# A change to a kernel

A Trainium2 kernel in raw Bass. Each change is traced through the code before it is run; then its result is given, and at the end why.

## The inputs

From the reference program:

~~~python
kernel_name = 'mk_seq_preln_d1_jaxref_r8_549cf1'
_drawn_inputs = setup_inputs
def setup_inputs(seed: int=0):
    np.random.seed(seed)
    _w = jnp.asarray
    def _L0_attn_setup():
        import jax, jax.numpy as jnp
        import numpy as np
        EPS = 1e-05
        HEADS = 16
        DIM_HEAD = 64
        SCALE = DIM_HEAD ** (-0.5)
        def _layernorm(x, g, b):
            mu = jnp.mean(x, axis=-1, keepdims=True)
            var = jnp.var(x, axis=-1, keepdims=True)
            return (x - mu) * jax.lax.rsqrt(var + EPS) * g + b
        key = jax.random.key(seed)
        ks = jax.random.split(key, 4)
        b, n, dim = (2, 256, 128)
        inner = HEADS * DIM_HEAD
        x = jax.random.normal(ks[0], (b, n, dim), dtype=jnp.float32)
        Wq = jax.random.normal(ks[1], (dim, inner), dtype=jnp.float32) * dim ** (-0.5)
        Wkv = jax.random.normal(ks[2], (dim, 2 * DIM_HEAD), dtype=jnp.float32) * dim ** (-0.5)
        Wo = jax.random.normal(ks[3], (inner, dim), dtype=jnp.float32) * inner ** (-0.5)
        return {'x': x, 'ln1_g': jnp.ones((dim,), jnp.float32), 'ln1_b': jnp.zeros((dim,), jnp.float32), 'Wq': Wq, 'Wkv': Wkv, 'Wo': Wo, 'ln2_g': jnp.ones((dim,), jnp.float32), 'ln2_b': jnp.zeros((dim,), jnp.float32)}
    _L0_attn_in = _L0_attn_setup()
    def _L0_ffn_setup():
        import jax, jax.numpy as jnp
        import numpy as np
        H = 128
        F = 512
        E = 8
        TOP_K = 2
        B, S = (1, 256)
        key = jax.random.key(seed)
        k0, k1, k2, k3 = jax.random.split(key, 4)
        hidden_states = jax.random.normal(k0, (B, S, H), dtype=jnp.float32)
        gate_w = jax.random.normal(k1, (E, H), dtype=jnp.float32) * 0.02
        gate_up_w = jax.random.normal(k2, (E, 2 * F, H), dtype=jnp.float32) * 0.02
        down_w = jax.random.normal(k3, (E, H, F), dtype=jnp.float32) * 0.02
        return {'hidden_states': hidden_states, 'gate_w': gate_w, 'gate_up_w': gate_up_w, 'down_w': down_w}
    _L0_ffn_in = _L0_ffn_setup()
    _d = {'L0_attn_x': _L0_attn_in['x'], 'L0_attn_ln1_g': _L0_attn_in['ln1_g'], 'L0_attn_ln1_b': _L0_attn_in['ln1_b'], 'L0_attn_Wq': _L0_attn_in['Wq'], 'L0_attn_Wkv': _L0_attn_in['Wkv'], 'L0_attn_Wo': _L0_attn_in['Wo'], 'L0_attn_ln2_g': _L0_attn_in['ln2_g'], 'L0_attn_ln2_b': _L0_attn_in['ln2_b'], 'L0_ffn_gate_w': _L0_ffn_in['gate_w'], 'L0_ffn_gate_up_w': _L0_ffn_in['gate_up_w'], 'L0_ffn_down_w': _L0_ffn_in['down_w']}
    _x0 = _d['L0_attn_x']
    _d['L0_attn_x'] = jax.random.normal(jax.random.fold_in(jax.random.key(seed), 1), (4, 512, 128), dtype=_x0.dtype)
    del _x0
    return _d
def setup_inputs(seed=0):
    import zlib
    import numpy as np
    out = dict(_drawn_inputs(seed))
    spreads = {'L0_attn_ln1_g': (1.0, 0.2),
     'L0_attn_ln1_b': (0.0, 0.1),
     'L0_attn_ln2_g': (1.0, 0.2),
     'L0_attn_ln2_b': (0.0, 0.1)}
    factors = {'L0_ffn_gate_w': 8.0, 'L0_ffn_gate_up_w': 8.0, 'L0_ffn_down_w': 8.0}
    for name, (base, spread) in spreads.items():
        noise = np.random.default_rng([zlib.crc32(name.encode()), seed]).standard_normal(out[name].shape)
        drawn = base * np.exp(spread * noise) if base else spread * noise
        out[name] = jnp.asarray(drawn.astype(out[name].dtype))
    for name, factor in factors.items():
        out[name] = (out[name] * factor).astype(out[name].dtype)
    return out
~~~

## The kernel

This version passes the check below. Parts that the changes do not touch are left out, as marked.

~~~python
from contextlib import ExitStack
import concourse.bass as bass
from concourse import mybir
F32 = mybir.dt.float32
F32R = mybir.dt.float32r
ALU = mybir.AluOpType
ACT = mybir.ActivationFunctionType
AX_X = mybir.AxisListType.X
P = 128
HEADS = 16
DH = 64
EPS = 1e-5
UH = 8
# ... lines 14 to 20 stand in the diff
    slots, lead = UH * JT, MAX_LEAD
    placed = []
    def place(slot, order, kind, u, a):
        placed.append((slot, order, (kind, u, a)))
    for n, kind in enumerate(IN_STEPS):
        place(FIRST_V_AT if kind in ("V", "VC") else -1000 + n, 4, kind, 0, 0)
        for b in range(1, units // 2):
            place(2 * slots * (b - 1) + IN_AT[n] + (LATER if b == 1 else 0), 4, kind, b, 0)
    for n, kind in enumerate(AFTER_STEPS):
        for b in range(units // 2 - 1):
            at = AFTER_AT if b < units // 2 - 2 else LATE_AFTER_AT
            place(2 * slots * (b + 1) + at[n], 4, kind, b, 0)
    for pair in range(units * UP):
        u, p = divmod(pair, UP)
        at = (-30, -13, *FIRST_Q_AT)[pair] if pair < 4 else 8 * pair - 19 - lead
        place(at, 3, "Q", u, p)
        place(at + 1, 3, "QHI", u, p)
        place(at + 1, 4, "QLO", u, p)
# ... lines 39 to 48 stand in the diff
        after = slots * (u + 1)
        if u < units - 1:
            place(after + SUM_AT[0], 5, "SUM", u, 0)
            place(after + SUM_AT[1], 5, "SUM", u, 1)
            place(after + RECIP_AT[4], 5, "RSPLIT", u, 0)
            for c in range(UP):
                place(after + RECIP_AT[c], 5, "RECIP", u, c)
                place(after + NORM_AT[c], 5, "NORM", u, c)
                place(after + NORM_AT[c] + OUT_LAG, 5, "OUT", u, c)
        else:
            for half, start in enumerate((after + HALF_AT[0], after + HALF_AT[1])):
# ... lines 60 to 63 left out
                for c in range(2):
                    pair = 2 * half + c
                    place(start + 6 + c, 8, "NORM", u, pair)
                    place(max(start + 8 + c, after + HALF_AT[1]), 9, "OUT", u, pair)
    for b in range(units // 2 - 1):
        place(slots * units + XSPLIT_AT[b], 9, "XSPLIT", b, 0)
    place(slots * units - 16, 9, "WSPLIT", 0, 0)
    return [step for _, _, step in sorted(placed, key=lambda entry: entry[:2])]
MAX_LEAD = 6
IN_STEPS = ("STAT0", "APPLY0", "XT", "XL", "K", "KL", "V", "VC")
IN_AT = (5, 14, 18, 18, 21, 22, 25, 26)
# ... lines 75 to 85 stand in the diff
FIRST_SHIFT_AT = (-6, 2)
FIRST_V_AT = 5
LATER = 8
VECTOR_HEADS = (3, 5, 7)
def shifts(units):
    return [(0, 2), (2, 2)] + [(head, 4) for head in range(4, units * UH, 4)]
def expert_groups(experts, batches):
    last = batches - 1
    first = [(0, g) for g in range(last)] + [(1, g) for g in range(last - 1)]
    first += [(0, last), (1, last - 1), (1, last)]
    return first + [(e, g) for e in range(2, experts) for g in range(batches)]
AFTER_STEPS = ("YT", "YSTAT", "YADD", "XSTAT", "XNORM", "X3T", "LOGIT", "CHOOSE0", "CHOOSE1", "CHOOSE2",
               "CHOOSE3", "CHOOSE4", "ROWS")
def kernel_body(nc, x, ln1_g, ln1_b, wq, wkv, wo, ln2_g, ln2_b, gate_wT, gate_upT, downT,
                              eye, head_rows, sum_rows, low_parts, lower, out):
    NB, S, D = x.shape
    T = NB * S
    TPB = S // P
    E = gate_wT.shape[1]
    F = gate_upT.shape[2] // 2
    FC = F // P
    UNITS = NB * HEADS // UH
    PAIRS = HEADS // 2
    SCALE = float(DH) ** -0.5
    assert D == P and S == 4 * P and JT == TPB and UNITS == 2 * NB
    x_t = x.rearrange("b (t p) d -> b p t d", p=P)
    out_t = out.rearrange("b (t p) d -> b p t d", p=P)
    combine_rows = nc.dram_tensor("combine_rows", [E, T], F32).ap()
    LB = NB - 1
    steps = attention_schedule(UNITS)
    shift_heads = shifts(UNITS)
    first_heads = [head for head, _ in shift_heads]
    groups = expert_groups(E, NB)
    last_unit = UNITS - 1
    with ExitStack() as whole:
        def sb(stack, name, shape, dt=F32):
            return stack.enter_context(nc.sbuf_tensor(name, shape, dt))
        def ps(stack, name, shape):
            return stack.enter_context(nc.psum_tensor(name, shape, F32))
        def sem(name):
            return whole.enter_context(nc.semaphore(name))
        ident = sb(whole, "ident", [P, P])
# ... lines 128 to 147 left out
        eqs = sb(whole, "eqs", [P, TPB, E, E])
        cnt = sb(whole, "cnt", [P, TPB, E])
        comb = sb(whole, "comb", [P, TPB, E])
        combT = sb(whole, "combT", [E, S])
        wgu_raw = sb(whole, "wgu_raw", [P, 2, 2 * F])
        wdn_raw = sb(whole, "wdn_raw", [P, 2, FC, P])
        xh = sb(whole, "xh", [P, 2, S], F32R)
# ... lines 155 to 168 stand in the diff
        consts2_in = sem("consts2_in")
        ln_stats = sem("ln_stats")
        ln_rstd = sem("ln_rstd")
        dve_own = sem("dve_own")
        pool_own = sem("pool_own")
        y_ready = sem("y_ready")
        xn_ready = sem("xn_ready")
        y_turned = sem("y_turned")
        z_ready = sem("z_ready")
        y_normed = sem("y_normed")
        y_added = sem("y_added")
        x3_ready = sem("x3_ready")
        x3_turned = sem("x3_turned")
        x3T_ready = sem("x3T_ready")
        logit_mm = sem("logit_mm")
        logit_less = sem("logit_less")
        prob_exp = sem("prob_exp")
        comb_ready = sem("comb_ready")
        comb_turned = sem("comb_turned")
        combT_ready = sem("combT_ready")
        rows_out = sem("rows_out")
        gu_in = [sem(f"gu_in{n}") for n in range(2)]
        dn_in = [sem(f"dn_in{n}") for n in range(2)]
        cb_in = [sem(f"cb_in{n}") for n in range(4)]
        w_split = sem("w_split")
        x3h_ready = sem("x3h_ready")
        x3l_ready = sem("x3l_ready")
# ... lines 196 to 207 left out
        def ln_moments(dve, tile):
# ... lines 209 to 211 left out
            for t in range(TPB):
                last = nc.vector.bn_stats(stats[:, t, :], tile[:, t, :])
            link(dve, last)
            for t in range(TPB):
                last = nc.vector.bn_aggr(moments[:, t, :], stats[:, t, :])
            last.then_inc(ln_stats, 1)
        def ln_rsqrt(pool, twice=False):
            scale, add = (1.0 + EPS, EPS * EPS) if twice else (1.0, EPS)
# ... lines 220 to 226 left out
            nc.gpsimd.tensor_tensor(offset[:, :], neg_mean[:, :], rstd[:, :], ALU.mult).then_inc(ln_rstd, 1)
        def ln_apply(act, dst, src):
            count["ln"] += 1
            act.wait_ge(ln_rstd, count["ln"])
            for t in range(TPB):
                last = nc.scalar.activation(dst[:, t, :], src[:, t, :], ACT.Identity, bias=offset[:, t:t + 1],
# ... lines 233 to 237 left out
        def after_tensor(pe, kind, b, bank):
            if kind == "YT":
                pe.wait_ge(y_ready, b + 1)
                for t in range(TPB):
                    last = nc.tensor.transpose(bank[:, t * P:(t + 1) * P], yT[:, t * P:(t + 1) * P], ident[:, :])
                last.then_inc(y_turned, 1)
            if kind == "X3T":
                pe.wait_ge(x3_ready, b + 1)
                for t in range(TPB):
                    last = nc.tensor.transpose(bank[:, t * P:(t + 1) * P], x3[:, t, :], ident[:, :])
                last.then_inc(x3_turned, 1)
            if kind == "LOGIT":
# ... lines 250 to 252 left out
                for t in range(TPB):
                    last = nc.tensor.matmul(bank[:, t * E:(t + 1) * E], x3T[:, b * S + t * P:b * S + (t + 1) * P],
                                            gw[:, :], start=True, stop=True)
                last.then_inc(logit_mm, 1)
            if kind == "ROWS":
                pe.wait_ge(comb_ready, b + 1)
                for t in range(TPB):
                    last = nc.tensor.transpose(bank[0:E, t * P:(t + 1) * P], comb[:, t, :], ident[:, :])
                last.then_inc(comb_turned, 1)
        def after_scalar(act, kind, b, bank):
            if kind == "YT":
                act.wait_ge(y_turned, b + 1)
                nc.scalar.activation(z[:, :, :], bank[:, :].rearrange("p (t d) -> p t d", d=P),
                                     ACT.Copy).then_inc(z_ready, 1)
# ... lines 267 to 272 left out
            if kind == "X3T":
                act.wait_ge(x3_turned, b + 1)
                nc.scalar.activation(x3T[:, b * S:(b + 1) * S], bank[:, :], ACT.Copy).then_inc(x3T_ready, 1)
            if kind == "CHOOSE0":
                act.wait_ge(logit_less, b + 1)
                nc.scalar.activation(pr[:, :, :], pr[:, :, :], ACT.Exp).then_inc(prob_exp, 1)
            if kind == "ROWS":
# ... lines 280 to 282 left out
                nc.scalar.activation(combT[:, :], bank[0:E, :], ACT.Copy).then_inc(combT_ready, 1)
        def after_gpsimd(pool, kind, b):
            if kind in ("YSTAT", "XSTAT"):
                ln_rsqrt(pool)
            if kind == "YADD":
# ... lines 288 to 295 left out
                nc.gpsimd.tensor_tensor(tiles, tiles, z[:, :, :], ALU.add).then_inc(y_added, 1)
        def after_vector(dve, kind, b, bank):
# ... lines 298 to 304 left out
            if kind == "CHOOSE0":
# ... lines 306 to 308 left out
                nc.vector.tensor_tensor(pr[:, :, :], logits, most[:, :].unsqueeze(2).broadcast_to([P, TPB, E]),
                                        ALU.subtract).then_inc(logit_less, 1)
# ... lines 311 to 326 left out
            if kind == "CHOOSE4":
# ... lines 328 to 333 left out
                nc.vector.tensor_tensor(comb[:, :, :], pr[:, :, :],
                                        over[:, :].unsqueeze(2).broadcast_to([P, TPB, E]),
                                        ALU.mult).then_inc(comb_ready, 1)
        def load_expert(sp, e):
            sp.dma_start(wgu_raw[:, e % 2, :], gate_upT[e]).then_inc(gu_in[e % 2], 16)
# ... lines 339 to 344 left out
        def x_high(act, g):
            nc.scalar.activation(x3h[:, g * S:(g + 1) * S], x3T[:, g * S:(g + 1) * S], ACT.Copy).then_inc(x3h_ready, 1)
        def x_low(dve, g):
            dve.wait_ge(x3h_ready, g + 1)
            nc.vector.tensor_tensor(x3l[:, g * S:(g + 1) * S], x3T[:, g * S:(g + 1) * S],
                                    x3h[:, g * S:(g + 1) * S].bitcast(F32), ALU.subtract).then_inc(x3l_ready, 1)
        def split_weights(pool, e):
            for raw_in, raw_ap, high, low in ((gu_in, wgu_raw[:, e % 2, :], wguh[e % 2][:, :], wgul[e % 2][:, :]),
# ... lines 353 to 356 left out
                nc.gpsimd.tensor_tensor(low, raw_ap, high.bitcast(F32), ALU.subtract).then_inc(w_split, 1)
        def after_sync(sp, kind, b):
            if kind == "ROWS":
                sp.wait_ge(combT_ready, b + 1)
                sp.dma_start(combine_rows[:, b * S:(b + 1) * S], combT[:, :]).then_inc(rows_out, 16)
        with ExitStack() as att:
            gcol = sb(att, "gcol", [P, 1])
            bcol = sb(att, "bcol", [P, 1])
# ... lines 365 to 379 stand in the diff
            sumsel = sb(att, "sumsel", [P, 3, 32])
            headsel = sb(att, "headsel", [P, UP, P], F32R)
            rih = sb(att, "rih", [P, S], F32R)
            rhl = sb(att, "rhl", [P, S], F32R)
            low_rows = sb(att, "low_rows", [P, 1])
            raw = sb(att, "raw", [P, RAW_SLOTS, S])
            ao = sb(att, "ao", [P, 2, S])
            rinv = sb(att, "rinv", [P, S])
            wq_raw = prob[:, 0, 0:2, :].rearrange("p a s -> p (a s)")
            wk_raw = prob[:, 1, 0, 0:P]
            wv_raw = prob[:, 1, 0, P:P + DH]
            hs_raw = prob[:, 1, 1, :].rearrange("p (u n) -> p u n", n=P)
            q_ps = ps(att, "q_ps", [P, S])
            max_ps = ps(att, "max_ps", [P, 2, S])
            s_ps = ps(att, "s_ps", [P, 2, S])
# ... lines 395 to 411 stand in the diff
            vector_heads = [h for h in range(UNITS * UH) if vector_sums(h)]
            vec_sum = sem("vec_sum")
            def sums_done(eng, heads):
                eng.wait_ge(head_sum, sum(h < heads for h in gpsimd_heads))
                if any(h < heads for h in vector_heads):
                    eng.wait_ge(vec_sum, sum(h < heads for h in vector_heads))
            def recips(u, pair):
                return u + 1 + (u == last_unit and pair >= 2)
            def k_bank(b):
                return pv_ps if b == 0 else q_ps
            block = att.enter_context(nc.Block())
            @block.sync
            def _(sp):
                sp.dma_start(x1[:, 0:TPB, :], x_t[0]).then_inc(x1_in[0], 16)
                for dst, src in ((ident[:, :], eye), (gcol[:, :], ln1_g.rearrange("(p o) -> p o", o=1)),
                                 (bcol[:, :], ln1_b.rearrange("(p o) -> p o", o=1)),
                                 (hs_raw, head_rows), (sumsel[:, :, :], sum_rows), (low_rows[:, :], low_parts)):
                    sp.dma_start(dst, src).then_inc(consts_in, 16)
                sp.dma_start(wk_raw[:, 0:DH], wkv[:, 0:DH]).then_inc(wkv_in, 16)
                sp.dma_start(wk_raw[:, DH:P], wkv[:, 0:DH]).then_inc(wkv_in, 16)
                sp.dma_start(wv_raw, wkv[:, DH:2 * DH]).then_inc(wkv_in, 16)
                sp.dma_start(wq_raw, wq).then_inc(wq_in, 16)
                sp.dma_start(wof[:, :, :], wo.rearrange("(c p) n -> p c n", p=P)).then_inc(wo_in, 16)
                for b in range(1, NB):
                    sp.dma_start(x1[:, b * TPB:(b + 1) * TPB, :], x_t[b]).then_inc(x1_in[b], 16)
                for dst, src in ((g2[:, :], ln2_g.partition_broadcast(P)), (b2[:, :], ln2_b.partition_broadcast(P)),
# ... lines 438 to 458 stand in the diff
            def _(pool):
                nc.gpsimd.memset(minus_half[:, :], -0.5).then_inc(half_set, 1)
                pool.wait_ge(half_set, 1)
                def split(raw_ap, high, low, done):
                    link_pool(pool, nc.gpsimd.tensor_scalar(high, raw_ap, 1.0, 1.0, ALU.mult, ALU.mult))
                    nc.gpsimd.tensor_tensor(low, raw_ap, high.bitcast(F32), ALU.subtract).then_inc(done, 1)
                for kind, u, a in steps:
                    if kind == "STAT0":
                        ln_rsqrt(pool, twice=True)
                    if kind == "STAT0" and u == 0:
                        pool.wait_ge(wkv_in, 48)
                        split(wk_raw, wkh[:, :], wkl[:, :], wkv_split)
                        split(wv_raw, wvh[:, :], wvl[:, :], wkv_split)
                        pool.wait_ge(wq_in, 16)
# ... lines 473 to 493 stand in the diff
                                                    prob[:, head % 4, 2:4, :], ALU.add).then_inc(prob_folded, 1)
                            pool.wait_ge(prob_folded, done + 1)
                            if head >= SUM_SLOTS:
                                pool.wait_ge(sum_mm, (head - SUM_SLOTS) // 4 + 1)
                            nc.gpsimd.tensor_tensor(psums[:, head % SUM_SLOTS, :], fold[:, 0, :], fold[:, 1, :],
                                                    ALU.add).then_inc(head_sum, 1)
                    if kind == "XL" and u >= 1:
                        pool.wait_ge(xh_ready, u + 1)
                        nc.gpsimd.tensor_tensor(xl[:, u % 2, :], xnT[:, :], xh[:, u % 2, :].bitcast(F32),
                                                ALU.subtract).then_inc(xl_ready, 1)
                    if kind in AFTER_STEPS:
                        after_gpsimd(pool, kind, u)
                    if kind == "WSPLIT":
                        pool.wait_ge(q_mm, UNITS * UP)
# ... lines 508 to 514 stand in the diff
                        dve.wait_ge(x1_in[b], 16)
                        ln_moments(dve, x1[:, b * TPB:(b + 1) * TPB, :])
                    if kind == "XT":
                        dve.wait_ge(x_turned, b + 1)
                        if b == 0:
                            dve.wait_ge(consts_in, 96)
                        else:
                            dve.wait_ge(xh_ready, b)
                            dve.wait_ge(xl_ready, b)
                        nc.vector.tensor_scalar(xnT[:, :], q_ps[:, :], gcol[:, :], bcol[:, :], ALU.mult,
                                                ALU.add).then_inc(xnT_sb, 1)
                    if kind == "XL" and b == 0:
                        dve.wait_ge(xh_ready, 1)
                        nc.vector.tensor_tensor(xl[:, 0, :], xnT[:, :], xh[:, 0, :].bitcast(F32),
# ... lines 529 to 556 stand in the diff
                                                ALU.add).then_inc(vec_sum, 1)
                    if kind == "RECIP":
                        half, n = divmod(a, 4)
                        quarter = slice(n * P, (n + 1) * P)
                        if n == 0:
                            dve.wait_ge(sum_mm, 2 * u + half + 1 if u == last_unit else 2 * (u + 1))
                        last = nc.vector.reciprocal(rinv[:, quarter], sum_ps[:, quarter])
                        if n == 3:
                            link(dve, last)
                    if kind == "RSPLIT":
                        if u >= 1:
                            dve.wait_ge(norm_mm, u * UP + 2 * a)
                        link(dve, nc.vector.tensor_copy(rih[:, :], rinv[:, :]))
                        nc.vector.scalar_tensor_tensor(out=rhl[:, :], in0=rih[:, :].bitcast(F32),
                                                       scalar=low_rows[:, 0:1], in1=rinv[:, :], op0=ALU.mult,
                                                       op1=ALU.add).then_inc(recip_done, 1)
                    if kind == "NORM":
# ... lines 574 to 578 left out
                        nc.vector.tensor_tensor(ao[:, k % 2, :], sum_ps[:, :], raw[:, k % RAW_SLOTS, :],
                                                ALU.mult).then_inc(ao_ready, 1)
# ... lines 581 to 585 left out
            def _(act):
                for kind, u, a in steps:
# ... lines 588 to 592 left out
                    if kind == "XT":
                        act.wait_ge(xnT_sb, b + 1)
                        if b >= 2:
                            act.wait_ge(q_mm, (b - 1) * PAIRS)
                        nc.scalar.activation(xh[:, b % 2, :], xnT[:, :], ACT.Copy).then_inc(xh_ready, 1)
                    if kind == "K":
                        act.wait_ge(k_mm, b + 1)
                        nc.scalar.activation(khh[:, b % 2, :], k_bank(b)[:, :], ACT.Copy).then_inc(kh_ready, 1)
                    if kind == "VC":
                        act.wait_ge(v_mm, b + 1)
# ... lines 603 to 637 stand in the diff
                        act.wait_ge(pv_mm, k + 1)
                        if k >= RAW_SLOTS:
                            act.wait_ge(ao_ready, k - RAW_SLOTS + 1)
                        nc.scalar.activation(raw[:, k % RAW_SLOTS, :], pv_ps[:, :], ACT.Copy).then_inc(raw_ready, 1)
                    if kind == "OUT" and (u * UP + a) % PAIRS == PAIRS - 1:
                        b = (u * UP + a) // PAIRS
                        act.wait_ge(out_mm, PAIRS * (b + 1))
                        if b >= 1:
# ... lines 646 to 652 stand in the diff
                        after_scalar(act, kind, b, q_ps)
            @block.tensor
            def _(pe):
                def product(dst, wh, wl, mh, ml, start, stop):
                    nc.tensor.matmul(dst, wh, mh, start=start, stop=False, skip_group_check=True)
                    nc.tensor.matmul(dst, wl, mh, start=False, stop=False, skip_group_check=True)
                    return nc.tensor.matmul(dst, wh, ml, start=False, stop=stop, skip_group_check=True)
                def bank_read(kind, u, a):
# ... lines 661 to 667 stand in the diff
                    b = u // 2
                    if kind in ("XT", "K", "V", "Q", "SHIFT", "YT", "X3T", "LOGIT", "ROWS") and (kind, u) != ("K", 0):
                        if in_bank:
                            pe.wait_ge(*bank_read(*in_bank))
                        in_bank = (kind, u, a)
                    if kind == "XT":
                        pe.wait_ge(xn_ready, u + 1)
                        for t in range(TPB):
                            last = nc.tensor.transpose(q_ps[:, t * P:(t + 1) * P], xn[:, t, :], ident[:, :])
                        last.then_inc(x_turned, 1)
                    if kind == "K":
                        pe.wait_ge(xl_ready, u + 1)
                        if u == 0:
                            pe.wait_ge(wkv_split, 2)
                        product(k_bank(u)[:, :], wkh[:, :], wkl[:, :], xh[:, u % 2, :], xl[:, u % 2, :],
                                True, True).then_inc(k_mm, 1)
                    if kind == "V":
                        for t in range(TPB):
                            tile = slice(t * P, (t + 1) * P)
                            last = product(q_ps[:, t * DH:(t + 1) * DH], xh[:, u % 2, tile], xl[:, u % 2, tile],
                                           wvh[:, :], wvl[:, :], t == 0, t == TPB - 1)
                        last.then_inc(v_mm, 1)
                    if kind == "Q":
                        c = (u * UP + a) % PAIRS
                        if u == 0 and a == 0:
                            pe.wait_ge(wq_split, 2)
                            pe.wait_ge(xl_ready, 1)
                        wcols = slice(c * P, (c + 1) * P)
# ... lines 696 to 743 stand in the diff
                            pe.wait_ge(raw_ready, k)
                        for hd in range(2):
                            head = 2 * k + hd
                            last = nc.tensor.matmul(pv_ps[DH * hd:DH * hd + DH, :], v[:, b % 2, jt, :],
                                                    prob[:, head % 4, jt, :], start=(jt == 0),
                                                    stop=(jt == JT - 1))
                        if jt == JT - 1:
                            last.then_inc(pv_mm, 1)
                    if kind == "SUM":
                        k = 2 * u + a
                        sums_done(pe, 4 * (k + 1))
                        if a == 0 and u >= 1:
                            pe.wait_ge(ao_ready, u * UP)
                        if a == 1 and u == last_unit:
                            pe.wait_ge(ao_ready, u * UP + 2)
                        for i in range(4):
                            last = nc.tensor.matmul(sum_ps[32 * i:32 * i + 32, :],
# ... lines 761 to 764 left out
                        last.then_inc(sum_mm, 1)
# ... lines 766 to 772 left out
                    if kind == "OUT":
# ... lines 774 to 776 left out
                        if k == 0:
                            pe.wait_ge(wo_in, 16)
# ... lines 779 to 784 left out
        with ExitStack() as moe:
# ... lines 786 to 803 left out
            (xe_ready, xeh_ready, xel_ready, gate_mm, up_mm, gelu_done, ha_ready,
             hh_ready, hl_ready, down_mm, acc_done, acc_turned, out_ready, out_sent) = [sem(n) for n in names]
# ... lines 806 to 821 left out
            def _(sp):
                def weights(e):
                    sp.wait_ge(w_split, 2 * (e - 1))
                    load_expert(sp, e)
                def combine(k):
                    sp.wait_ge(xe_ready, k - 3)
# ... lines 828 to 833 left out
                sp.wait_ge(rows_out, 16 * NB)
# ... lines 835 to 838 left out
                for b in range(NB):
                    sp.wait_ge(out_ready, b + 1)
# ... lines 841 to 843 left out
            def _(pool):
# ... lines 845 to 866 left out
            def _(dve):
# ... lines 868 to 922 left out
            def _(act):
# ... lines 924 to 942 left out
            def _(pe):
# ... lines 944 to 955 left out
                def turn_result(b):
# ... lines 957 to 961 left out
                    for t in range(TPB):
                        last = nc.tensor.transpose(turn_ps[b % 2][:, t * P:(t + 1) * P],
# ... lines 964 to 1043 left out
~~~

## The check

Each version is built for the chip and then run in the instruction-level simulator with its race detector on. The run must end, and the outputs must be finite and agree with the reference within bounds. A version can fail by a data race, a semaphore race, a deadlock, NaN or inf, wrong values, a read of memory that it has not written, or a refusal by the build. The simulator fills memory that was never written with NaN and refuses most reads of bytes that still belong to an earlier tile. The race detector takes semaphore waits and drains, with what follows from them, as order. Queue order serves between TensorE's matmuls and transposes, except in the row-tile case below; on another engine it does not order a compute instruction's write after an earlier compute instruction's read, whatever the distance. It also counts as data races, when nothing orders them, two engines on one PSUM bank and 32-partition quadrant, reads included; two matmuls from different row tiles of one tiling mode into one bank and quadrant; and two Pool instructions in which different Q7 cores both read or both write the same 16 partitions, the cores being counted from each operand's start partition. A wait on an engine's compute instruction covers its earlier compute instructions. Most reads of SBUF or PSUM bytes last written under another tensor's name are refused, padding included.

## Change 1, to the kernel above

~~~diff
--- before.py
+++ after.py
@@ -14,7 +14,7 @@
 UP = UH // 2
 JT = 4
 TOP_K = 2
-Q_SLOTS = 12
+Q_SLOTS = 6
 SUM_SLOTS = 6
 RAW_SLOTS = 5
 def attention_schedule(units):
@@ -39,10 +39,10 @@
         for jt in range(JT):
             place(8 * pair + PV_AT[jt], 2, "PV", u, p * JT + jt)
         place(8 * pair + PV_AT[-1] + 1, 1, "RAW", u, p)
-    for n in range(units * slots):
-        u, a = divmod(n, slots)
-        place(n, 0, "EXP", u, a)
-        place(n - 15 if n < 12 else (n - 12) // 2 if n < 32 else n - 16 - lead, 1, "MAX", u, a)
+    for n in range(units * UP * JT):
+        u, a = divmod(n, UP * JT)
+        place(2 * n, 0, "EXP", u, a)
+        place(FIRST_MAX_AT[n] if n < len(FIRST_MAX_AT) else 2 * n - 16 - lead, 1, "MAX", u, a)
     for n, (head, _) in enumerate(shifts(units)):
         place(FIRST_SHIFT_AT[n] if n < 2 else JT * head - lead + 1, 3, "SHIFT", n, 0)
     for u in range(units):
@@ -75,11 +75,12 @@
 AFTER_AT = (29, 30, 33, 43, 51, 52, 54, 54, 55, 57, 58, 60, 62)
 LATE_AFTER_AT = (29, 30, 33, 41, 44, 46, 47, 48, 49, 50, 52, 54, 56)
 EXPERT_AFTER_AT = (0, 0, 2, 5, 7, 9, 10, 10, 10, 12, 12, 14, 16)
-PV_AT = (6, 8, 9, 11)
-NORM_AT = (14, 17, 19, 22)
+PV_AT = (3, 5, 7, 9)
+FIRST_MAX_AT = (-15, -13, -11, -9, -7, -5, 0, 1, 2, 3, 4, 5, 6, 7, 8, 9)
+NORM_AT = (15, 18, 20, 23)
 OUT_LAG = 5
-RECIP_AT = (6, 7, 8, 10, 12)
-SUM_AT = (-7, 5)
+RECIP_AT = (8, 9, 10, 12, 13)
+SUM_AT = (-7, 7)
 HALF_AT = (-9, 0)
 XSPLIT_AT = (-15, -9, -9)
 FIRST_Q_AT = (-3, 3)
@@ -155,14 +156,15 @@
         xl = sb(whole, "xl", [P, 2, S], F32R)
         wqh = sb(whole, "wqh", [P, HEADS * DH], F32R)
         wql = sb(whole, "wql", [P, HEADS * DH], F32R)
-        q_hl = sb(whole, "q_hl", [P, Q_SLOTS, S], F32R)
-        q_hm = sb(whole, "q_hm", [P, Q_SLOTS, S], F32R)
+        qh = sb(whole, "qh", [P, Q_SLOTS, S], F32R)
+        ql = sb(whole, "ql", [P, Q_SLOTS, S], F32R)
+        x3_low = sb(whole, "x3_low", [P, T], F32R)
         wguh, wgul = [wqh], [wql]
         wdnh, wdnl = ([part[:, 0, :].rearrange("p (c n) -> p c n", n=P)] for part in (xh, xl))
-        assert (UNITS * UH - 4) % Q_SLOTS == 0 and 2 * F == HEADS * DH and (NB - 1) % 2 == 1
-        cb = q_hl[:, 4:8, :].bitcast(F32)
-        x3h = q_hm[:, 4:8, :].rearrange("p g s -> p (g s)")
-        x3l = q_hm[:, 8:12, :].rearrange("p g s -> p (g s)")
+        assert (UNITS * UP - 2) % Q_SLOTS == 0 and 2 * F == HEADS * DH and (NB - 1) % 2 == 1
+        cb = qh[:, 2:6, :].bitcast(F32)
+        x3h = ql[:, 2:6, :].rearrange("p g s -> p (g s)")
+        x3l = x3_low[:, :]
         half_set = sem("half_set")
         x1_in = [sem(f"x1_in{b}") for b in range(NB)]
         consts_in = sem("consts_in")
@@ -365,15 +367,16 @@
             xn = x3
             xnT = z[:, :, :].rearrange("p t d -> p (t d)")
             khh = sb(att, "khh", [P, 2, S], F32R)
-            kly = sb(att, "kly", [P, 2, S], F32R)
+            klo = sb(att, "klo", [P, 2, S], F32R)
             v = sb(att, "v", [P, 2, TPB, DH])
             wkh = sb(att, "wkh", [P, P], F32R)
             wkl = sb(att, "wkl", [P, P], F32R)
             wvh = sb(att, "wvh", [P, DH], F32R)
             wvl = sb(att, "wvl", [P, DH], F32R)
             wof = sb(att, "wof", [P, PAIRS, P])
-            rowmax = sb(att, "rowmax", [P, 2, TPB, 4])
-            mrow = sb(att, "mrow", [4, 2, S], F32R)
+            rowmax = sb(att, "rowmax", [P, 2, TPB, P])
+            mrow = sb(att, "mrow", [P, 2, S], F32R)
+            pick_row = sb(att, "pick_row", [P, 2, P], F32R)
             prob = sb(att, "prob", [P, 4, JT, S])
             fold = sb(att, "fold", [P, 2, S])
             psums = sb(att, "psums", [P, SUM_SLOTS, S])
@@ -395,17 +398,16 @@
             pv_ps = ps(att, "pv_ps", [P, S])
             sum_ps = ps(att, "sum_ps", [P, S])
             y_ps = ps(att, "y_ps", [P, S])
-            names = """wkv_in wq_in wo_in ones_set wkv_split wq_split headsel_set
+            names = """wkv_in wq_in wo_in rows_set wkv_split wq_split headsel_set
                 x_turned xnT_sb xh_ready xl_ready k_mm kh_ready kl_ready v_mm v_ready
-                q_mm q_hi q_lo q_top max_mm max_done shift_mm mrow_ready score_mm exp_done
+                q_mm q_hi q_lo max_mm max_done shift_mm mrow_ready score_mm exp_done
                 pv_mm raw_ready prob_folded head_sum sum_mm recip_done norm_mm ao_ready
                 out_mm""".split()
-            (wkv_in, wq_in, wo_in, ones_set, wkv_split, wq_split, headsel_set,
+            (wkv_in, wq_in, wo_in, rows_set, wkv_split, wq_split, headsel_set,
              x_turned, xnT_sb, xh_ready, xl_ready, k_mm, kh_ready, kl_ready, v_mm, v_ready,
-             q_mm, q_hi, q_lo, q_top, max_mm, max_done, shift_mm, mrow_ready, score_mm, exp_done,
+             q_mm, q_hi, q_lo, max_mm, max_done, shift_mm, mrow_ready, score_mm, exp_done,
              pv_mm, raw_ready, prob_folded, head_sum, sum_mm, recip_done, norm_mm, ao_ready,
              out_mm) = [sem(n) for n in names]
-            mrow_in = [sem(f"mrow_in{n}") for n in range(2)]
             def vector_sums(head):
                 return head // UH == last_unit and head % UH in VECTOR_HEADS
             gpsimd_heads = [h for h in range(UNITS * UH) if not vector_sums(h)]
@@ -438,21 +440,13 @@
                                  (gw[:, :], gate_wT), (tri[:, :, :], lower)):
                     sp.dma_start(dst, src).then_inc(consts2_in, 16)
                 for kind, u, a in steps:
-                    if kind == "SHIFT":
-                        head, heads = shift_heads[u]
-                        sp.wait_ge(mrow_ready, u + 1)
-                        if head >= Q_SLOTS:
-                            sp.wait_ge(score_mm, (head + heads - Q_SLOTS) * JT)
-                        slot = head % Q_SLOTS
-                        sp.dma_start(q_hm[DH:DH + 1, slot:slot + heads, :].bitcast(F32),
-                                     mrow[0:heads, u % 2, :].bitcast(F32)).then_inc(mrow_in[u % 2], 16)
                     if kind in AFTER_STEPS:
                         after_sync(sp, kind, u)
                     if kind == "V" and u == NB - 1:
                         for e in range(2):
                             load_expert(sp, e)
                 sp.wait_ge(rows_out, 16 * (NB - 1))
-                sp.wait_ge(score_mm, (UNITS * UH - 4) * JT)
+                sp.wait_ge(score_mm, (UNITS * UP - 2) * JT)
                 for k in range(4):
                     load_combine(sp, k)
             @block.gpsimd
@@ -473,21 +467,17 @@
                         for c in range(2):
                             half = slice(c * S, (c + 1) * S)
                             split(wq_raw[:, half], wqh[:, half], wql[:, half], wq_split)
-                    if kind == "Q":
-                        k = u * UP + a
-                        pool.wait_ge(q_hi, 2 * (k + 1))
-                        slots = slice(2 * k % Q_SLOTS, 2 * k % Q_SLOTS + 2)
-                        nc.gpsimd.tensor_scalar(q_hm[0:DH, slots, :], q_hl[0:DH, slots, :].bitcast(F32),
-                                                1.0, 1.0, ALU.mult, ALU.mult).then_inc(q_top, 1)
-                        if k == 0:
-                            pool.wait_ge(consts_in, 96)
-                            nc.gpsimd.tensor_scalar(headsel[:, :, :], hs_raw, 1.0, 1.0, ALU.mult,
-                                                    ALU.mult).then_inc(headsel_set, 1)
+                    if kind == "Q" and u == 0 and a == 0:
+                        pool.wait_ge(consts_in, 96)
+                        nc.gpsimd.tensor_scalar(headsel[:, :, :], hs_raw, 1.0, 1.0, ALU.mult,
+                                                ALU.mult).then_inc(headsel_set, 1)
                     if kind == "EXP" and a % JT == JT - 1:
-                        head = u * UH + a // JT
-                        if not vector_sums(head):
+                        pair = u * UP + a // JT
+                        for head in (2 * pair, 2 * pair + 1):
+                            if vector_sums(head):
+                                continue
                             done = gpsimd_heads.index(head)
-                            pool.wait_ge(exp_done, (head + 1) * JT)
+                            pool.wait_ge(exp_done, (pair + 1) * JT)
                             if done >= 1:
                                 pool.wait_ge(head_sum, done)
                             nc.gpsimd.tensor_tensor(fold[:, :, :], prob[:, head % 4, 0:2, :],
@@ -508,7 +498,12 @@
                         split_weights(pool, 0)
             @block.vector
             def _(dve):
-                nc.vector.memset(kly[DH:DH + 1, :, :].bitcast(F32), 1.0).then_inc(ones_set, 1)
+                nc.vector.memset(rowmax[:, :, :, :], 0.0)
+                dve.wait_ge(consts_in, 96)
+                for row in range(2):
+                    last = nc.vector.tensor_tensor(pick_row[:, row, :], ident[:, row:row + 1].broadcast_to([P, P]),
+                                                   ident[:, DH + row:DH + row + 1].broadcast_to([P, P]), ALU.add)
+                last.then_inc(rows_set, 1)
                 for kind, u, a in steps:
                     b = u
                     if kind == "STAT0":
@@ -529,28 +524,27 @@
                                                 ALU.subtract).then_inc(xl_ready, 1)
                     if kind == "KL":
                         dve.wait_ge(kh_ready, b + 1)
-                        nc.vector.tensor_tensor(kly[0:DH, b % 2, :], k_bank(b)[0:DH, :],
-                                                khh[0:DH, b % 2, :].bitcast(F32),
+                        nc.vector.tensor_tensor(klo[:, b % 2, :], k_bank(b)[:, :], khh[:, b % 2, :].bitcast(F32),
                                                 ALU.subtract).then_inc(kl_ready, 1)
                     if kind == "QLO":
-                        for hd in range(2):
-                            h = 2 * (u * UP + a) + hd
-                            dve.wait_ge(q_hi, h + 1)
-                            nc.vector.tensor_tensor(q_hl[DH:P, h % Q_SLOTS, :], q_ps[DH * hd:DH * hd + DH, :],
-                                                    q_hl[0:DH, h % Q_SLOTS, :].bitcast(F32),
-                                                    ALU.subtract).then_inc(q_lo, 1)
+                        k = u * UP + a
+                        dve.wait_ge(q_hi, k + 1)
+                        nc.vector.tensor_tensor(ql[:, k % Q_SLOTS, :], q_ps[:, :], qh[:, k % Q_SLOTS, :].bitcast(F32),
+                                                ALU.subtract).then_inc(q_lo, 1)
                     if kind == "MAX":
-                        k = u * UH * JT + a
-                        head, it = divmod(k, JT)
-                        group, i = divmod(head, 4)
+                        k = u * UP * JT + a
+                        pair, it = divmod(k, JT)
+                        group, row = divmod(pair, 2)
                         dve.wait_ge(max_mm, k + 1)
-                        if i == 0 and it == 0 and group >= 2:
+                        if k == 0:
+                            dve.wait_ge(rows_set, 1)
+                        if row == 0 and it == 0 and group >= 2:
                             dve.wait_ge(shift_mm, group)
-                        nc.vector.tensor_reduce(rowmax[:, group % 2, it, i:i + 1], max_ps[:, k % 2, :], AX_X,
-                                                ALU.max).then_inc(max_done, 1)
-                    if kind == "EXP" and a % JT == JT - 1 and vector_sums(u * UH + a // JT):
-                        head = u * UH + a // JT
-                        dve.wait_ge(exp_done, (head + 1) * JT)
+                        heads = rowmax[:, group % 2, it, :].rearrange("p (h c) -> p h c", c=DH)
+                        nc.vector.tensor_reduce(heads[:, :, row], max_ps[:, :, :], AX_X, ALU.max).then_inc(max_done, 1)
+                    if kind == "EXP" and a % JT == JT - 1 and vector_sums(u * UH + 2 * (a // JT) + 1):
+                        head = u * UH + 2 * (a // JT) + 1
+                        dve.wait_ge(exp_done, (u * UP + a // JT + 1) * JT)
                         dve.wait_ge(sum_mm, (head - SUM_SLOTS) // 4 + 1)
                         nc.vector.tensor_reduce(psums[:, head % SUM_SLOTS, :],
                                                 prob[:, head % 4, :, :].rearrange("p j s -> p s j"), AX_X,
@@ -603,35 +597,35 @@
                         nc.scalar.activation(v[:, b % 2, :, :], q_ps[:, 0:TPB * DH].rearrange("p (t d) -> p t d", d=DH),
                                              ACT.Copy).then_inc(v_ready, 1)
                     if kind == "SHIFT":
-                        heads = shift_heads[u][1]
                         act.wait_ge(shift_mm, u + 1)
                         if u >= 2:
-                            act.wait_ge(mrow_in[u % 2], 16 * (u // 2))
-                        nc.scalar.activation(mrow[0:heads, u % 2, :], q_ps[0:heads, :], ACT.Copy,
+                            head, heads = shift_heads[u - 2]
+                            act.wait_ge(score_mm, (head + heads) // 2 * JT)
+                        nc.scalar.activation(mrow[:, u % 2, :], q_ps[:, :], ACT.Copy,
                                              scale=-1.0).then_inc(mrow_ready, 1)
                     if kind == "QHI":
                         k = u * UP + a
                         act.wait_ge(q_mm, k + 1)
-                        if 2 * k >= Q_SLOTS:
-                            act.wait_ge(score_mm, (2 * k + 2 - Q_SLOTS) * JT)
-                        for hd in range(2):
-                            nc.scalar.activation(q_hl[0:DH, (2 * k + hd) % Q_SLOTS, :], q_ps[DH * hd:DH * hd + DH, :],
-                                                 ACT.Copy).then_inc(q_hi, 1)
+                        if k >= Q_SLOTS:
+                            act.wait_ge(score_mm, (k + 1 - Q_SLOTS) * JT)
+                        nc.scalar.activation(qh[:, k % Q_SLOTS, :], q_ps[:, :], ACT.Copy).then_inc(q_hi, 1)
                     if kind == "EXP":
-                        k = u * UH * JT + a
-                        head, jt = divmod(k, JT)
+                        k = u * UP * JT + a
+                        pair, jt = divmod(k, JT)
                         act.wait_ge(score_mm, k + 1)
                         if k == 0:
                             act.wait_ge(wkv_split, 2)
                             act.wait_ge(wq_split, 2)
                             act.wait_ge(headsel_set, 1)
-                        elif head >= 4 and jt == 0:
-                            act.wait_ge(pv_mm, (head - 4) // 2 + 1)
-                            if vector_sums(head - 4):
-                                act.wait_ge(vec_sum, vector_heads.index(head - 4) + 1)
-                            else:
-                                act.wait_ge(prob_folded, gpsimd_heads.index(head - 4) + 1)
-                        nc.scalar.activation(prob[:, head % 4, jt, :], s_ps[:, k % 2, :], ACT.Exp,
+                        elif pair >= 2 and jt == 0:
+                            act.wait_ge(pv_mm, pair - 1)
+                            for head in (2 * pair - 4, 2 * pair - 3):
+                                if vector_sums(head):
+                                    act.wait_ge(vec_sum, vector_heads.index(head) + 1)
+                                else:
+                                    act.wait_ge(prob_folded, gpsimd_heads.index(head) + 1)
+                        two = slice(2 * (pair % 2), 2 * (pair % 2) + 2)
+                        nc.scalar.activation(prob[:, two, jt, :], s_ps[:, :, :], ACT.Exp,
                                              scale=SCALE).then_inc(exp_done, 1)
                     if kind == "RAW":
                         k = u * UP + a
@@ -646,7 +640,7 @@
                             act.wait_ge(y_turned, b)
                         nc.scalar.activation(yT[:, :], y_ps[:, :], ACT.Copy).then_inc(y_ready, 1)
                     if kind == "XSPLIT":
-                        act.wait_ge(score_mm, (UNITS * UH - 4) * JT)
+                        act.wait_ge(score_mm, (UNITS * UP - 2) * JT)
                         act.wait_ge(x3T_ready, b + 1)
                         x_high(act, b)
                     if kind in AFTER_STEPS:
@@ -661,7 +655,7 @@
                     if kind in AFTER_STEPS:
                         return after_bank_read(kind, u)
                     return {"XT": (xnT_sb, u + 1), "K": (kl_ready, u + 1), "V": (v_ready, u + 1),
-                            "Q": (q_lo, 2 * (u * UP + a + 1)), "SHIFT": (mrow_ready, u + 1)}[kind]
+                            "Q": (q_lo, u * UP + a + 1), "SHIFT": (mrow_ready, u + 1)}[kind]
                 pe.wait_ge(consts_in, 96)
                 in_bank = None
                 for kind, u, a in steps:
@@ -696,48 +690,57 @@
                         product(q_ps[:, :], wqh[:, wcols], wql[:, wcols], xh[:, b % 2, :], xl[:, b % 2, :],
                                 True, True).then_inc(q_mm, 1)
                     if kind == "MAX":
-                        i, it = divmod(a, JT)
-                        k = u * UH * JT + a
+                        k = u * UP * JT + a
+                        pair, it = divmod(k, JT)
                         if it == 0:
-                            pe.wait_ge(q_lo, u * UH + i + 1)
-                        if k >= 2:
-                            pe.wait_ge(max_done, k - 1)
-                        nc.tensor.matmul(max_ps[:, k % 2, :], q_hl[:, k // JT % Q_SLOTS, it * P:(it + 1) * P],
-                                         khh[:, b % 2, :], start=True, stop=True).then_inc(max_mm, 1)
+                            pe.wait_ge(q_hi, pair + 1)
+                        if k >= 1:
+                            pe.wait_ge(max_done, k)
+                        for hd in range(2):
+                            rows = slice(DH * hd, DH * hd + DH)
+                            last = nc.tensor.matmul(max_ps[:, hd, :], qh[rows, pair % Q_SLOTS, it * P:(it + 1) * P],
+                                                    khh[rows, b % 2, :], start=True, stop=True)
+                        last.then_inc(max_mm, 1)
                     if kind == "SHIFT":
                         head, heads = shift_heads[u]
-                        pe.wait_ge(max_done, (head + heads) * JT)
-                        group, i = divmod(head, 4)
+                        pe.wait_ge(max_done, (head + heads) // 2 * JT)
                         for t in range(TPB):
-                            last = nc.tensor.transpose(q_ps[0:heads, t * P:(t + 1) * P],
-                                                       rowmax[:, group % 2, t, i:i + heads],
+                            last = nc.tensor.transpose(q_ps[:, t * P:(t + 1) * P], rowmax[:, head // 4 % 2, t, :],
                                                        ident[:, :])
                         last.then_inc(shift_mm, 1)
                     if kind == "EXP":
-                        k = u * UH * JT + a
-                        i, jt = divmod(a, JT)
-                        if k == 0:
-                            pe.wait_ge(ones_set, 1)
+                        k = u * UP * JT + a
+                        pair, jt = divmod(k, JT)
                         if a == 0 and u % 2 == 0:
                             pe.wait_ge(kl_ready, b + 1)
-                        if jt == 0 and k // JT in first_heads:
-                            n = first_heads.index(k // JT)
-                            pe.wait_ge(mrow_in[n % 2], 16 * (n // 2 + 1))
-                        if a % (2 * JT) == 0:
-                            pe.wait_ge(q_top, u * UP + i // 2 + 1)
-                        if k >= 2:
-                            pe.wait_ge(exp_done, k - 1)
+                        if jt == 0:
+                            pe.wait_ge(q_lo, pair + 1)
+                        if jt == 0 and 2 * pair in first_heads:
+                            pe.wait_ge(mrow_ready, first_heads.index(2 * pair) + 1)
+                        if k >= 1:
+                            pe.wait_ge(exp_done, k)
                         keys = slice(jt * P, (jt + 1) * P)
-                        slot = k // JT % Q_SLOTS
-                        nc.tensor.matmul(s_ps[:, k % 2, :], khh[:, b % 2, keys], q_hl[:, slot, :],
-                                         start=True, stop=False)
-                        nc.tensor.matmul(s_ps[:, k % 2, :], kly[0:DH + 1, b % 2, keys],
-                                         q_hm[0:DH + 1, slot, :],
-                                         start=False, stop=True).then_inc(score_mm, 1)
+                        slot = pair % Q_SLOTS
+                        shift = [n for n, (head, _) in enumerate(shift_heads) if head <= 2 * pair][-1]
+                        halves = [slice(DH * hd, DH * hd + DH) for hd in range(2)]
+                        for hd, rows in enumerate(halves):
+                            nc.tensor.matmul(s_ps[:, hd, :], khh[rows, b % 2, keys], qh[rows, slot, :],
+                                             start=True, stop=False, skip_group_check=True)
+                        for hd, rows in enumerate(halves):
+                            nc.tensor.matmul(s_ps[:, hd, :], khh[rows, b % 2, keys], ql[rows, slot, :],
+                                             start=False, stop=False, skip_group_check=True)
+                        for hd, rows in enumerate(halves):
+                            nc.tensor.matmul(s_ps[:, hd, :], klo[rows, b % 2, keys], qh[rows, slot, :],
+                                             start=False, stop=False, skip_group_check=True)
+                        for hd, rows in enumerate(halves):
+                            last = nc.tensor.matmul(s_ps[:, hd, :], pick_row[rows, pair % 2, :],
+                                                    mrow[rows, shift % 2, :], start=False, stop=True,
+                                                    skip_group_check=True)
+                        last.then_inc(score_mm, 1)
                     if kind == "PV":
                         pair, jt = divmod(a, JT)
                         k = u * UP + pair
-                        pe.wait_ge(exp_done, k * 2 * JT + JT + jt + 1)
+                        pe.wait_ge(exp_done, k * JT + jt + 1)
                         if a == 0:
                             pe.wait_ge(v_ready, b + 1)
                         if jt == 0 and k >= 1:
~~~

### Trace

1. The diff in order.
 - Constants: `Q_SLOTS` 12 to 6, now counted in pairs.
 - Schedule: EXP and MAX run once per pair and key or row tile, EXP at `2 * n`, MAX at `FIRST_MAX_AT[n]` and then `2 * n - 16 - lead`. PV, NORM, RECIP and SUM offsets move.
 - Buffers: `q_hl`/`q_hm` become `qh`/`ql`; `x3_low` is new; the `cb` and `x3h` aliases move.
 - Attention buffers: `kly` becomes `klo`; `rowmax` grows to `[P, 2, TPB, P]`, `mrow` to `[P, 2, S]`; `pick_row` is new.
 - Semaphores: `q_top`, `ones_set`, `mrow_in` go; `rows_set` comes.
 - Sync: the SHIFT DMA goes. Pool: the `q_hm` copy goes and folding covers two heads per pair.
 - Vector: memset of `rowmax`, build of `pick_row`, new KL, QLO, MAX, vector sum. Scalar: new SHIFT, QHI, EXP.
 - Tensor: MAX and EXP work in 64-row halves, SHIFT transposes all 128 columns, PV waits on per-pair counts.

2. Sizes and slots. NB=4, S=512, UNITS=8, UP=4, so 32 pairs. `(32 - 2) % 6` is 0, so the assert holds. Pairs 30 and 31 use slots 0 and 1, and `cb`, `x3h` use 2 to 5, freed at `score_mm` 120, which sync and XSPLIT wait for. `qh` and `ql` each shrink from 24 to 12 KiB; `x3_low` adds 8, `rowmax` about 4, `mrow` nothing per partition, `pick_row` 1. The total falls.

3. Are the 64-row halves legal in PSUM? `max_ps[:, hd, :]` and `s_ps[:, hd, :]` are 512 fp32 each, one 2 KiB bank. Half 0 always writes bank 0 and half 1 bank 1, so no bank receives two row tiles. All four EXP products of a half stay in its row tile, and only the first has `start=True`, so one group owns each bank. The increment sits on the last matmul; the Trainium skill's tensor page says matmuls complete in program order. That closes the bank question.

4. Who writes `pick_row` before the PE reads it? Vector does, after `consts_in` 96, which six DMAs of 16 supply. Row r is one at partitions r and 64+r, zero elsewhere. The PE has no `rows_set` wait, but EXP at k=0 waits `kl_ready` 1, raised by a later Vector instruction, and that wait covers the earlier ones. The memset of `rowmax` precedes `rows_set`, and MAX k=0 on Vector waits `rows_set` 1, so its first write is ordered after the memset. Closed.

5. The q chain. ACT QHI writes `qh` slot k%6 after `score_mm` (k-5)*4, that is pairs through k-6 scored; the earlier MAX reads of that slot are on the PE ahead of those scores. `ql` is written after `q_hi` k+1. PE EXP waits `q_lo` pair+1, PE MAX waits `q_hi` pair+1. Q k=4 is at 7 and needs nothing; Q k=6 is at 23 while pair 0 finishes at slot 6. Closed.

6. EXP and PV. PE EXP k waits `exp_done` k, so both `s_ps` banks are read before being rewritten. ACT for pair 2 waits `pv_mm` 1 and folds of heads 0 and 1. PV pair 0 is at 3, 5, 7, 9, after EXPs at 0, 2, 4, 6. Head 6 on Pool needs `sum_mm` 1, from SUM(0,0) at 25; pair 3 finishes exp at 30 and SUM(0,1) is at 39. No cycle shows. For the last unit, the vector heads are 59, 61 and 63, each the odd head of its pair, which the new Vector test matches.

7. `mrow` reuse. ACT SHIFT 2 waits `score_mm` 4, the reads of shift 0 by pair 0; SHIFT 3 waits 8, for pair 1. SHIFT 4 waits 16. PE pair 0 waits `mrow_ready` 1, pair 1 waits 2, pair 2 waits 3. Consistent.

8. `rowmax`: does the widened SHIFT read meet a Vector write? Vector writes `heads[:, :, row]`, which is columns row and 64+row of `rowmax[:, group % 2, it, :]`, with `group, row = divmod(pair, 2)`. Pair 0 writes columns 0 and 64, pair 1 columns 1 and 65, both in buffer 0. The PE reads `rowmax[:, head // 4 % 2, t, :]`, every column. For SHIFT 2 and later, one shift covers four heads and waits for both pairs. The first two shifts are `(0, 2), (2, 2)`, so SHIFT 0 waits only `(0 + 2) // 2 * 4` = 4.

9. The order around SHIFT 0. `FIRST_MAX_AT` puts n=0..3 (pair 0) at -15, -13, -11, -9, and n=4, 5 (pair 1) at -7, -5. `FIRST_SHIFT_AT` puts SHIFT 0 at -6. So the PE issues MAX 4, then SHIFT 0, then MAX 5. PE MAX 4 waits `max_done` 4 and raises `max_mm` to 5. Vector MAX 4 waits `max_mm` 5 and writes columns 1 and 65 of `rowmax[:, 0, 0, :]`, raising `max_done` to 5. SHIFT 0's transpose for t=0 reads columns 0 to 127 of exactly that row, after `max_done` 4 alone.

10. Does another wait order them? The only extra wait before SHIFT 0 is `bank_read` of the previous user of `q_ps`. Q pairs sit at -30, -13, -3, 3, so that user is Q 1 and the wait is `q_lo` 2. Vector's QLO 1 is at -12, ahead of its MAX 4 at -7, so it does not cover the write. In the other direction Vector MAX 4 waits for `max_mm` 5, raised before SHIFT 0 on the PE, so it does not follow the read either. MAX 5 is different: its `max_mm` 6 comes from a matmul behind SHIFT 0, so its write follows the read. The MAX 4 pair stays open: a PE read and a Vector write of the same bytes, unordered.

11. Values would survive: a stale or fresh column 1 lands in partitions 1 and 65 of `mrow[:, 0, :]`, and `pick_row[:, 0, :]` multiplies those by zero. That does not remove the unordered access. SHIFT 1 waits `max_done` 8 and the next writes go to buffer 1, so it is clean.

12. Forecast. Buffers, banks, counts and the build look sound on the printed lines. The transpose of SHIFT 0 against Vector's MAX 4 write into `rowmax[:, 0, 0, 1]` and column 65 is unordered on every schedule and comes early in the run. A data race is the expected first failure.

Verdict before the run: it fails with a data race (chance of passing: 6 in 100).

### Result

The version failed with a data race.

~~~text
RaceCondition: Single-core race (core 0)
WRITE(rowmax) without proper synchronization with prior op READ(rowmax) which is PE instruction #24, but this WRITE is only synchronized with PE instructions through #23.
Prior Instruction I-2122 :  PE Matmult wait:S[max_done]>=4 out=[dt.float32@q_ps_set:[[512, 128], [1, 128]]] in=[dt.float32@ident_set:[[128, 128], [1, 128]], dt.float32@rowmax_set:[[1024, 128], [1, 128]]] start_tensor_calc=True stop_tensor_calc=True is_transpose=True tile_size=(128, 128) tile_position=(0, 0) 
Current Instruction I-616 : DVE TensorReduce wait:S[max_mm]>=5 out=[dt.float32@rowmax_set+1:[[1024, 128], [64, 2]]] in=[dt.float32@max_ps_set:[[1024, 128], [512, 2], [1, 512]]] op=AluOpType.max axis=AxisListType.X  update:S[max_done]++1
~~~

## Trying a fix

Steps 9 and 10 found it: PE #24, SHIFT 0's transpose behind `max_done` 4, reads what DVE I-616 (`max_mm` 5) writes. The repair tried here holds pair 1's first write until `shift_mm` 1; a Vector wait supplies that and keeps the schedule.

~~~diff
--- before.py
+++ after.py
@@ -539,4 +539,6 @@
                         if k == 0:
                             dve.wait_ge(rows_set, 1)
+                        if k == JT:
+                            dve.wait_ge(shift_mm, 1)
                         if row == 0 and it == 0 and group >= 2:
                             dve.wait_ge(shift_mm, group)
~~~

`shift_mm` 1 is raised by the last transpose of SHIFT 0, so every pair 1 write follows all four reads. SHIFT 0 needs only `max_done` 4 and `q_lo` 2, both raised before Vector MAX 4, so the new wait closes no cycle. Later reuse of `rowmax` already waits `shift_mm` 2 and up. What remains is a fault hidden behind this early one, chiefly in left-out lines or the last unit; the printed counts look consistent. Chance of passing: 86 in 100.

The patched version deadlocked.

~~~text
DeadlockException: Deadlock detected!
simulate(): machine quiescent with 58 timeline(s) still parked — deadlock:
  core 0 I-115: parked on SemWait { wait: SyncWait { sync_type: semaphore, id: 162, ant_name: Some("exp_done"), wait_mode: sem_ge_imm, wait_value: Some(4), wait_reg: None }, receive_overhead_ns: 35 }
  core 0 I-117: parked on DeviceAcquire { device: Engine { engine: Pool, component: WAIT_STAGE }, role: OTHER, parts: DeviceParts { mask: 65535, mode: 0 } }
  core 0 I-119: parked on DeviceAcquire { device: Engine { engine: Pool, component: WAIT_STAGE }, role: OTHER, parts: DeviceParts { mask: 65535, mode: 0 } }
  core 0 I-1403: parked on SemWait { wait: SyncWait { sync_type: semaphore, id: 161, ant_name: Some("score_mm"), wait_mode: sem_ge_imm, wait_value: Some(3), wait_reg: None }, receive_overhead_ns: 8 }
[cut]
~~~

### A second try, on top of the first

The run no longer reports the `rowmax` race; a second fault it hid now shows. In the cut message I-115 waits for `exp_done` 4, as Pool's first fold does, and I-1403 for `score_mm` 3, as scalar EXP 2 does. So the PE stopped before EXP 2, slot 4. The changed `PV_AT = (3, 5, 7, 9)` puts PV 0 at slot 3, where `a == 0` waits `v_ready` 1. V of batch 0 stands at `FIRST_V_AT`, 5, behind that wait on the PE, so neither V nor EXP 2 is issued. Formerly PV began at 6. V must precede slot 3. `FIRST_V_AT` governs only batch 0's V and VC; at 2, order 4, both follow SHIFT 1 and precede PV 0. Later batches have V 33 or more slots ahead.

~~~diff
--- before.py
+++ after.py
@@ -86,5 +86,5 @@
 FIRST_Q_AT = (-3, 3)
 FIRST_SHIFT_AT = (-6, 2)
-FIRST_V_AT = 5
+FIRST_V_AT = 2
 LATER = 8
 VECTOR_HEADS = (3, 5, 7)
~~~

At slot 2 the PE has issued EXP 1 and SHIFT 1, so V's bank wait `mrow_ready` 2 can be met: it needs `max_done` 8, and MAX 7 stands at slot 1. VC then raises `v_ready` 1 for PV 0, and Q 3 waits for the same count. No cycle is left at the start. The risk is a third fault, behind both, in the sums, the last unit or the left-out lines; the printed slots there look consistent. Chance of passing: 83 in 100.

The patched version passed the check.

The run confirms both edits together on the check's schedule; neither was passed alone, and the patched version was not run on a chip. The patch cures both faults. It gives up the overlap of Vector's MAX 4 with SHIFT 0 and puts V of batch 0 ahead of PV 0 on the PE. The first try's "the printed counts look consistent" did not hold for `v_ready`: PV 0 stood at 3 and waited for `v_ready` 1, while V stood behind it on the PE at 5. Setting `FIRST_SHIFT_AT[0]` to -8 would by the code also remove the race, since `max_mm` 5 would then come from a matmul behind SHIFT 0; it was not run.

## Why change 1 failed

Two rules decide the case. The first is the check's: only semaphore waits and drains, with what follows from them, order two engines. Before the change the transpose read `i:i + heads`, columns 0 and 1 only, while heads 2 and 3 wrote others, so the shared buffer did no harm.

The second comes from the order of one queue: a wait on the PE must not need work that only a later PE instruction starts. Before the change the first PV stood at 6, behind V at 5; the new `PV_AT` took that margin away.

By the code a chip would keep its values in the `rowmax` race: either content is finite and lands in `mrow` rows 1 and 65, which `pick_row[:, 0, :]` multiplies by zero. Not run. The wait of the first PV for V is a cycle in the program itself.

The trace in hindsight. The forecast of the first failure was right. Steps 9 and 10 decided it, and the message reports the write-after-read direction, one of the two that step 10 left open. Step 6 fell short: it put the first PV at 3, did not compare it with V at 5, and wrote "No cycle shows"; the run of the first try met that deadlock. The patched version leaves the 64-row halves, the `pick_row` build and the `mrow` waits as they were and passes, which fits the closures in steps 3, 4 and 7. Step 11's claim that values would survive follows from the code but was not run.

To carry over. When a transpose is widened from the finished columns to a whole row of a shared buffer, check that each write of the other columns is ordered either before the read or after it, especially where the first groups are smaller than the buffer's grouping. When a step is moved earlier in a schedule, check that none of its waits needs work, directly or through another engine, that only a later instruction of the same queue starts.
